# A change to a kernel

A Trainium2 kernel in raw Bass. Each change is traced through the code before it is run; then its result is given, and at the end why.

## The inputs

From the reference program:

~~~python
kernel_name = 'mk_gnn_ffn_d4_gnn_r16_95bd05'
~~~

The reference program's inputs, by name, type and shape:

~~~text
x: float32 [3125, 256]
src: int32 [50000]
dst: int32 [50000]
edge_attr_256: float32 [50000, 256]
L0_gnn_W_lin: float32 [256, 256]
L0_gnn_b_lin: float32 [256]
L0_gnn_W_gat: float32 [256, 256]
L0_gnn_attn_l: float32 [8, 32]
L0_gnn_attn_r: float32 [8, 32]
L0_gnn_gat_bias: float32 [256]
L0_ffn_router_w: float32 [32, 256]
L0_ffn_router_b: float32 [32]
L0_ffn_W1: float32 [32, 256, 64]
L0_ffn_b1: float32 [32, 64]
L0_ffn_W2: float32 [32, 64, 256]
L0_ffn_b2: float32 [32, 256]
L1_gnn_W1: float32 [256, 256]
L1_gnn_b1: float32 [256]
L1_gnn_W2: float32 [256, 256]
L1_gnn_b2: float32 [256]
L1_gnn_W3: float32 [256, 256]
L1_gnn_b3: float32 [256]
L1_gnn_W4: float32 [8, 256]
L1_gnn_b4: float32 [8]
L1_gnn_W5: float32 [8, 256]
L1_gnn_b5: float32 [8]
L1_ffn_Wr: float32 [256, 8]
L1_ffn_br: float32 [8]
L1_ffn_W1: float32 [8, 256, 512]
L1_ffn_b1: float32 [8, 512]
L1_ffn_W2: float32 [8, 512, 256]
L1_ffn_b2: float32 [8, 256]
L1_ffn_gamma: float32 [256]
L1_ffn_beta: float32 [256]
L2_gnn_W1: float32 [4, 256, 512]
L2_gnn_b1: float32 [4, 512]
L2_gnn_bn1_gamma: float32 [4, 512]
L2_gnn_bn1_beta: float32 [4, 512]
L2_gnn_W2: float32 [4, 512, 256]
L2_gnn_b2: float32 [4, 256]
L2_gnn_bn2_gamma: float32 [4, 256]
L2_gnn_bn2_beta: float32 [4, 256]
L2_ffn_Wg: float32 [256, 8]
L2_ffn_bg: float32 [8]
L2_ffn_bias: float32 [8]
L2_ffn_W1: float32 [8, 256, 512]
L2_ffn_b1: float32 [8, 512]
L2_ffn_W2: float32 [8, 512, 256]
L2_ffn_b2: float32 [8, 256]
L3_gnn_W: float32 [256, 256]
L3_gnn_att_src: float32 [8, 32]
L3_gnn_att_dst: float32 [8, 32]
L3_gnn_bias: float32 [256]
L3_gnn_ln_gamma: float32 [256]
L3_gnn_ln_beta: float32 [256]
L3_ffn_attention_mask: float32 [8, 1, 1, 256]
L3_ffn_wr: float32 [256, 1]
L3_ffn_br: float32 [1]
L3_ffn_w1: float32 [256, 1024]
L3_ffn_b1: float32 [1024]
L3_ffn_w2: float32 [1024, 256]
L3_ffn_b2: float32 [256]
~~~

## The kernel

This version passes the check below. Parts that the changes do not touch are left out, as marked.

~~~python
from contextlib import ExitStack, contextmanager
import numpy as np
import concourse.bass as bass
from concourse import mybir
F32 = mybir.dt.float32
I32 = mybir.dt.int32
U32 = mybir.dt.uint32
BF16 = mybir.dt.bfloat16
U16 = mybir.dt.uint16
ALU = mybir.AluOpType
ACT = mybir.ActivationFunctionType
AX = mybir.AxisListType
ENGINE = mybir.EngineType
N, E, D = 3125, 50000, 256
P = 125
T = N // P
EP = 128
CS = -(-E // EP)
# ... lines 19 to 21 left out
QUAD = 4
RING = 64
LOOPS = CS // RING
S = -(-(CS + T - 1) // QUAD) * QUAD
TAIL = S - LOOPS * RING
BANKS = 8
RUNS = 16
RC = -(-CS // RUNS)
C = RUNS * RC
RUN = RC * EP
# ... lines 32 to 37 left out
EH = TH * H
WINDOW = 2 * 128 - H
EDGE_COLS = 512
# ... lines 41 to 46 left out
UNIT = 5
# ... lines 48 to 50 left out
STRIP_COLS = (T + 1) * STRIP
STRIP_SLOTS = 8
# ... lines 53 to 60 stand in the diff
class Tools:
    def __init__(self, steps, loads=()):
        self.steps, self.loads = steps, loads
class Steps:
    def __init__(self, eng, sem):
        self.eng, self.sem, self.n, self.i, self.per = eng, sem, 0, None, 0
# ... lines 67 to 73 left out
    def wait(self, n=None):
# ... lines 75 to 88 left out
class Stage:
    def __init__(self, nc, g, name):
        self.nc, self.g, self.name, self.ctx, self.taken = nc, g, name, ExitStack(), []
# ... lines 92 to 97 left out
    def sb(self, name, shape, dt=F32):
        return self.ctx.enter_context(self.nc.sbuf_tensor(f"{self.name}_{name}", shape, dt))
# ... lines 100 to 105 left out
    def sems(self, name, n):
        return [self.sem(f"{name}{i}") for i in range(n)]
    def gathers(self, n, count, first=0):
        numbers = range(first, first + n)
        got = [self.g.gather_sems[i] for i in numbers], [self.g.gathered[i] for i in numbers]
        for k, i in enumerate(numbers):
            self.g.gathered[i] += 16 * (count[k] if isinstance(count, list) else count)
        return got
    def dram(self, name, shape, dt=F32):
        return self.nc.dram_tensor(f"{self.name}_{name}", shape, dt, kind="Internal").ap()
# ... lines 116 to 135 left out
    last = T // GRP - 1
# ... lines 137 to 145 left out
    last = T // GRP - 1
# ... lines 147 to 186 left out
        first = st.sb("first", [1, CS])
# ... lines 188 to 204 left out
        last = st.sb("last", [P, C])
# ... lines 206 to 223 left out
        x_in, small_in, win_in, rows_in = st.sem("x_in"), st.sem("small_in"), st.sem("win_in"), st.gathers(4, 1)[0]
        tabs_out, tabs_in, made = st.sem("tabs_out"), st.sem("tabs_in"), st.sem("made")
        spread_first, summed, dv, steps_known = st.sem("spread_first"), st.sem("summed"), st.sem("dv"), st.sem("steps_known")
# ... lines 227 to 399 left out
def norm_stats(nc, g, name, values=None):
# ... lines 401 to 428 left out
            def _(act):
                act.wait_ge(var_ready, 1)
                act.activation(sd[:], var[:], ACT.Sqrt, bias=eps[:]).then_inc(sd_ready, 1)
def sum_rows(nc, g, name, table, acc):
    with Stage(nc, g, name) as st:
        rows = st.sb("rows", [EP, RING, D])
        hot, part = hots(nc, g, st)
        landed, hot_ready, summed, added = (st.sem(n) for n in ("landed", "hot_ready", "summed", "added"))
        rows_in, before = ring_gathers(st)
        with st.block() as block:
            @block.gpsimd
            def _(pool):
                gather_chunks(pool, g, table, rows, rows_in, summed)
            @block.sync
            def _(sp):
                def quad(s, j):
                    if chunks_in(s, j):
                        wait_for_rows(sp, rows_in, before, s, j)
                        sp.sem_inc(landed, chunks_in(s, j))
                for_quads(sp, quad)
            @block.vector
            def _(v):
                v.sem_inc(added, BANKS)
                for_quads_ahead(v, lambda s, j: make_hot(v, g, hot, s, j, hot_ready),
                                lambda s, j: add_parts(nc, v, g, acc, part, D, s, j, summed, added))
            @block.tensor
            def _(pe):
                multiply_steps(nc, pe, g, hot, part, rows, D, hot_ready, added, landed, summed)
# ... lines 457 to 466 left out
        acc = st0.sb("acc", [P, T, D])
        ring = st0.sb("ring", [128, UNITS_HELD, 3, UNIT * P])
# ... lines 469 to 481 left out
                def _(sp):
                    load_layer(sp, A, 0, w1, w2, cols, w_in)
                    for q in range(UNITS_HELD):
                        load_adjacency(sp, g, adj, ring, 0, 0, q)
                    sp.wait_ge(w_in, 48)
# ... lines 487 to 503 left out
    last = T // GRP - 1
# ... lines 505 to 546 left out
        summed, turn_ready, z_done, z_out = (st.sem(n) for n in ("summed", "turn_ready", "z_done", "z_out"))
# ... lines 548 to 671 left out
        hid_ready, turned, put = (st.sem(n) for n in ("hid_ready", "turned", "put"))
# ... lines 673 to 706 left out
def to_first_edges(pool, g, ready, by, values, done):
    for t in range(T):
# ... lines 709 to 715 stand in the diff
            firsts = st.sb("firsts", [EP, C, H])
            block_in = st.sb("block_in", [EP, 4, RUNS * H])
            tp = [st.ps(f"tp{j}", [128, 512]) for j in range(4)]
            firsts_in, block_ready, turned, put, gated = (st.sem(n) for n in ("firsts_in", "block_ready", "turned", "put", "gated"))
            by_run = firsts[:].rearrange("p (r c) h -> p c r h", r=RUNS)
            with st.block() as block:
# ... lines 722 to 727 stand in the diff
                    for c in range(RC):
# ... lines 729 to 734 stand in the diff
                        pe.wait_ge(block_ready, c + 1)
                        if c >= 4:
                            pe.wait_ge(put, c - 3)
                        pe.transpose(tp[c % 4][:, 0:EP], block_in[:, c % 4, :], g.ident[0:EP, 0:EP]).then_inc(turned, 1)
                @block.vector
                def _(v):
                    v.tensor_scalar(gate[:], g.border[:], -1.0, 1.0, ALU.mult, ALU.add).then_inc(gated, 1)
                    for c in range(RC):
                        v.wait_ge(turned, c + 1)
# ... lines 744 to 751 stand in the diff
        hot = st.sb("hot", [P, AHEAD, 2, BC])
# ... lines 753 to 755 left out
        hot_ready, looked_up, picked, added, put, mixed, extra_in = (
            st.sem(n) for n in ("hot_ready", "looked_up", "picked", "added", "put", "mixed", "extra_in"))
        places_in = st.sems("places_in", LOADS)
        ring.rows_in, ring.before = ring_gathers(st)
        more = st.sb("more", [128, RUN]) if extra is not None else None
        with st.block() as block:
            @block.sync
            def _(sp):
                if extra is not None:
                    sp.dma_start(more[:], extra).then_inc(extra_in, 16)
# ... lines 766 to 772 left out
            def _(pool):
                if extra is not None:
# ... lines 775 to 780 stand in the diff
                    n, j = u // GROUP, u % GROUP
# ... lines 782 to 812 left out
            def _(pe):
# ... lines 814 to 820 left out
                def add_tiles(u):
# ... lines 822 to 825 left out
                    pe.matmul(joined[b % 2][:, 0:BC], g.of_head[0:EH, (RUNS - 1 - r) * H:(RUNS - 1 - r) * H + 128], pick[:, u % AHEAD, :],
                              start=(r == 0), stop=(r == RUNS - 1)).then_inc(added, 1)
                look_up(0)
                for u in range(UNITS_ALL):
# ... lines 830 to 836 stand in the diff
        rows = st.sb("rows", [1, 4, 128])
# ... lines 838 to 842 left out
        first = st.sb("first", [128, RUN]) if out_b is None else None
        ways = [(out_f[:], gate[:, 0:RUN], values[:])]
        ends_at = [out_f[:, RUN - 1:RUN]]
        if out_b is None:
            ends_at = [first[:, RUN - 1:RUN]]
        else:
            ways.append((out_b[:, ::-1], gate[:, RUN:0:-1], values[:, ::-1]))
# ... lines 850 to 855 stand in the diff
                for n, has in enumerate((g.has_border, g.has_border_back)):
                    if op == "max":
                        q.mark(v.tensor_scalar(gates[:, n:n + 1], has[:], -BIG, None, ALU.mult))
# ... lines 859 to 883 left out
            def _(pe):
                pe.wait_ge(ends, 1)
                for n, end in enumerate(ends_at):
                    for m, c in enumerate((end, gates[:, n:n + 1])):
                        pe.transpose(rp[0:1, (2 * n + m) * 128:(2 * n + m + 1) * 128], c, g.ident[:]).then_inc(turned, 1)
# ... lines 889 to 913 stand in the diff
                q.mark(v.scalar_tensor_tensor(logit[:], logit[:], slope, logit[:], ALU.mult, ALU.max))
            q.wait()
        def second(v, q):
# ... lines 917 to 921 left out
        def third(v, q):
            q.then(v.tensor_scalar(gate[:], g.border[:], -1.0, 1.0, ALU.mult, ALU.add))
        def fourth(v, q):
            q.then(v.tensor_tensor(fwd[:], fwd[:], bwd[:], ALU.add))
# ... lines 926 to 944 stand in the diff
                        if m >= 4:
                            pe.wait_ge(put, m - 3)
                        pe.transpose(tp[m % 4][:, 0:128], x[:, c * EP:(c + 1) * EP], g.ident[:]).then_inc(turned, 1)
                @block.vector
                def _(v):
# ... lines 950 to 953 left out
                    if mean is not None:
# ... lines 955 to 967 stand in the diff
            st.sem(n) for n in ("hot_ready", "weight_ready", "msg_ready", "summed", "added"))
        cleared = st.sem("cleared")
        if edge is not None:
            feats_t, result, kept_in = edge
            ef = st.sb("ef", [128, SLOTS, KD, EDGE_COLS])
            own = st.ps("own", [128, 512])
            ef_in = st.sems("ef_in", SLOTS)
            projected, own_put, own_out = st.sem("projected"), st.sem("own_put"), st.sem("own_out")
            ef_v = feats_t.rearrange("(k p) e -> p k e", p=128)
        with st.block() as block:
            @block.scalar
            def _(act):
# ... lines 980 to 984 left out
                for c in range(0, CS, QUAD):
# ... lines 986 to 989 left out
                    if c >= RING:
                        act.wait_ge(summed, c + n - 1 - RING + T)
                    act.activation(rows[:, c % RING:c % RING + n, D:], weight[:, c:c + n, :], ACT.Copy).then_inc(weight_ready, 1)
                if edge is not None:
                    for b in range(put, LOOPS + 1):
# ... lines 995 to 1001 stand in the diff
                def step(s, j):
                    make_hot(v, g, hot, s, j, hot_ready)
# ... lines 1004 to 1010 stand in the diff
# ... lines 1011 to 1016 left out
            def _(pe):
                def project(s, j):
# ... lines 1019 to 1023 left out
                    else:
                        pe.wait_ge(ef_in[slot], s * (16 * QUADS // SLOTS // RING) + 16 * (q // SLOTS + 1))
                        units = [(q, 0, EDGE_COLS)]
                    if q == 0:
                        pe.wait_ge(own_put, LOOPS if isinstance(s, int) else s // RING)
                    for r, lo, n in units:
                        for k in range(KD):
                            mm = pe.matmul(own[:, 0:n], g.edge_proj[:, k, (RUNS - 1 - r) * H:(RUNS - 1 - r) * H + 128], ef[:, slot, k, lo:lo + n],
                                           start=(r == 0 and k == 0), stop=(r == RUNS - 1 and k == KD - 1))
                    mm.then_inc(projected, 1)
# ... lines 1034 to 1051 stand in the diff
                    sp.dma_start(result[:, LOOPS * EDGE_COLS:], kept_in[:, LOOPS * EDGE_COLS:]).then_inc(own_out, 16)
                    sp.wait_ge(own_out, 32)
def attention_in(nc, g, name, lin, w, att, feat, ends, table, el):
    with Stage(nc, g, name) as st:
# ... lines 1056 to 1071 left out
        kept = st.sem("kept")
        (sent,), (before,) = st.gathers(1, T)
# ... lines 1074 to 1091 left out
            def _(pool):
                to_first_edges(pool, g, ends_ready, 2, ends[:, :, H:], sent)
# ... lines 1094 to 1177 left out
def gat(nc, g, A):
    norm_stats(nc, g, "gat_norm")
    with Stage(nc, g, "gat") as st0:
# ... lines 1181 to 1198 stand in the diff
            z = st.sb("z", [P, GRP, D])
# ... lines 1200 to 1202 left out
                def _(sp):
                    sp.dma_start(bias[:], spread(A["L0_gnn_gat_bias"])).then_inc(b_in, 16)
# ... lines 1205 to 1216 left out
def gat_loops(nc, g, A):
    norm_stats(nc, g, "loops_norm")
    with Stage(nc, g, "loops") as st0:
        table = st0.dram("table", (N, D))
        el = st0.sb("el", [P, 2, EH])
        ends = st0.sb("ends", [P, T, 2 * H])
        with Stage(nc, g, "loops_feat") as st:
            feat = st.sb("feat", [P, T, D])
            attention_in(nc, g, "loops_in", None, A["L3_gnn_W"],
                         [a.rearrange("h d -> (h d)") for a in (A["L3_gnn_att_src"], A["L3_gnn_att_dst"])], feat, ends, table, el)
# ... lines 1227 to 1238 stand in the diff
            own, most, edge_scale, own_scale, den = (st.sb(n, [P, T, H]) for n in ("own", "most", "edge_scale", "own_scale", "den"))
# ... lines 1240 to 1242 left out
            with st.block() as block:
                @block.sync
                def _(sp):
                    sp.dma_start(bias[:], spread(A["L3_gnn_bias"])).then_inc(b_in, 16)
                    for t in range(0, T, GRP):
                        sp.dma_start(feat[:, t:t + GRP, :], table.rearrange("(t p) d -> p t d", p=P)[:, t:t + GRP, :]).then_inc(feat_in, 16)
                @block.scalar
                def _(act):
                    act.wait_ge(before_exp, 1)
                    act.activation(edge_scale[:], edge_scale[:], ACT.Exp).then_inc(exps, 1)
                    act.activation(own_scale[:], own_scale[:], ACT.Exp).then_inc(exps, 1)
# ... lines 1254 to 1280 left out
def add_normed(nc, g, name, values, gamma, beta):
    with Stage(nc, g, name) as st:
# ... lines 1283 to 1285 left out
        with st.block() as block:
            @block.sync
            def _(sp):
                sp.dma_start(gb[:, 0, :], spread(gamma)).then_inc(c_in, 16)
                sp.dma_start(gb[:, 1, :], spread(beta)).then_inc(c_in, 16)
            @block.vector
            def _(v):
                q = Steps(v, dv)
                v.wait_ge(c_in, 32)
                with q.loop(T // GRP, GRP + 3) as i:
                    x = g.x[:, at(i, GRP), :]
                    for j in range(GRP):
                        t = i * GRP + j
                        q.mark(v.tensor_scalar(z[:, j, :], values[:, bass.ds(t, 1), 0:D].rearrange("p t d -> p (t d)"), g.mean[:, bass.ds(t, 1)],
                                               g.rstd[:, bass.ds(t, 1)], ALU.subtract, ALU.mult))
                    q.wait()
# ... lines 1302 to 1310 stand in the diff
        own_in = st.sems("own_in", RING // 2 // QUAD)
# ... lines 1312 to 1314 left out
        with st.block() as block:
            @block.scalar
            def _(act):
                for c in range(0, CS, QUAD):
                    n = min(QUAD, CS - c)
                    if c >= RING:
                        act.wait_ge(summed, c + n - 1 - RING + T)
                    act.activation(rows[:, c % RING:c % RING + n, D], mean[:, c:c + n], ACT.Copy).then_inc(msg_ready, 1)
                    for k in range(c, c + n):
                        act.wait_ge(mixed, k + 1)
# ... lines 1325 to 1345 stand in the diff
                        v.tensor_tensor(rows[:, k:k + n, 0:D], rows[:, k:k + n, 0:D], own[:, k % OWN:k % OWN + n, :], ALU.add).then_inc(mixed, n)
# ... lines 1347 to 1351 left out
            def _(pe):
                def quad(s, j):
                    for k, slot in enumerate(load_steps(nc, ENGINE.PE, g.slot_of, s + j, QUAD, RING - 1), j):
# ... lines 1355 to 1361 left out
                        pe.matmul(part[k % BANKS][:, 0:D + 1], hot[:, k % BANKS, :], rows[:, bass.ds(slot, 1), :].rearrange("p a d -> p (a d)"),
                                  start=True, stop=True).then_inc(summed, 1)
                for_quads(pe, quad)
def edge_gat(nc, g, A):
    norm_stats(nc, g, "edge_norm")
    with Stage(nc, g, "edge") as st0:
# ... lines 1368 to 1385 stand in the diff
        w1 = st.sb("w1", [128, KD, D])
# ... lines 1387 to 1393 left out
        rows = st.sb("rows", [P, T, D])
# ... lines 1395 to 1399 left out
        w_in, made, proj_done, proj_ready, dv, normed, x_turned, x_t_ready, kept, e_done, e_out, out = (
            st.sem(n) for n in ("w_in", "made", "proj_done", "proj_ready", "dv", "normed", "x_turned", "x_t_ready", "kept", "e_done", "e_out", "out"))
        (sent,), (before,) = st.gathers(1, T)
# ... lines 1403 to 1419 left out
            def _(pool):
                to_first_edges(pool, g, e_out, 1, ends[:, :, H:], sent)
# ... lines 1422 to 1493 left out
        w_in, normed, turned, x_t_ready, done, taken, own_put, alone_put, bent, x_added, dv = (
            st.sem(n) for n in ("w_in", "normed", "turned", "x_t_ready", "done", "taken", "own_put", "alone_put", "bent", "x_added", "dv"))
# ... lines 1496 to 1498 left out
            def _(sp):
                sp.dma_start(w23[:, :, 0:D], A["L1_gnn_W2_t"].rearrange("(k p) n -> p k n", p=128)).then_inc(w_in, 16)
                sp.dma_start(w23[:, :, D:], A["L1_gnn_W3_t"].rearrange("(k p) n -> p k n", p=128)).then_inc(w_in, 16)
                sp.dma_start(w1[:], A["L1_gnn_W1_t"].rearrange("(k p) n -> p k n", p=128)).then_inc(w_in, 16)
                for n, v in enumerate((A["L1_gnn_b2"], A["L1_gnn_b3"], A["L1_gnn_b1"])):
                    sp.dma_start(b[:, n, :], spread(v)).then_inc(w_in, 16)
# ... lines 1505 to 1578 left out
        w_in, normed, turned, part_ready, kept, done, out = (
            st.sem(n) for n in ("w_in", "normed", "turned", "part_ready", "kept", "done", "out"))
        with st.block() as block:
            @block.sync
            def _(sp):
                if heads is not None:
                    sp.dma_start(w[:], heads).then_inc(w_in, 16)
                    sp.dma_start(b[:], spread(bias)).then_inc(w_in, 16)
# ... lines 1587 to 1639 left out
        hid_done, hid_ready, taken, put, dv = (st.sem(n) for n in ("hid_done", "hid_ready", "taken", "put", "dv"))
# ... lines 1641 to 1700 left out
        w_in, normed, turned, turn_ready, kept, done, out = (
            st.sem(n) for n in ("w_in", "normed", "turned", "turn_ready", "kept", "done", "out"))
# ... lines 1703 to 1764 left out
        dv, waited, gap_ready, exp_ready = (st.sem(n) for n in ("dv", "waited", "gap_ready", "exp_ready"))
# ... lines 1766 to 1799 left out
                def _(act):
                    act.wait_ge(gap_ready, 1)
                    act.activation(share[:, :, 1], share[:, :, 1], ACT.Exp).then_inc(exp_ready, 1)
# ... lines 1803 to 1807 left out
        before = st.sb("before", [P, P])
# ... lines 1809 to 1811 left out
        gate = st.sb("gate", [P, experts, T])
# ... lines 1813 to 1826 left out
        made, ready, counted, dv = (st.sem(n) for n in ("made", "ready", "counted", "dv"))
        with st.block() as block:
            @block.gpsimd
            def _(pool):
                pool.iota(pid[:], pattern=[[0, 1]], base=0, channel_multiplier=1, allow_small_or_imprecise_dtypes=True).then_inc(made, 1)
                pool.iota(starts[:], pattern=[[P, T]], base=0, channel_multiplier=0, allow_small_or_imprecise_dtypes=True).then_inc(made, 1)
                pool.iota(number[:], pattern=[[BODY_TILES, SEAT_BODIES], [1, 4]], base=0, channel_multiplier=0,
                          allow_small_or_imprecise_dtypes=True).then_inc(made, 1)
                pool.memset(ones[:], 1.0).then_inc(made, 1)
# ... lines 1836 to 1899 left out
            rows = st1.sb("rows", [P, T, D])
            logit = st1.sb("logit", [P, T, experts])
# ... lines 1902 to 1912 left out
                    def _(pool):
                        for n in range(top):
                            for t in range(T):
                                pool.indirect_dma_start(out=g.seats, out_offset=bass.IndirectOffsetOnAxis(ap=seat[:, n, t:t + 1], axis=0),
                                                        in_=rows[:, t, :], in_offset=None).then_inc(sent, 16)
                    @block.sync
                    def _(sp):
                        sp.wait_ge(g.weights_in, g.weights_due)
                        sp.wait_ge(sent, before + 16 * top * T)
        expert_tiles(nc, g, f"{name}_ffn", expert_of, w1s, b1s, w2s, b2s, results, experts, hidden, HM, FB)
        seats_back(nc, g, f"{name}_back", seat, share, results, top, relu)
def expert_tiles(nc, g, name, expert_of, w1s, b1s, w2s, b2s, results, experts, hidden, HM, FB):
    BT = BODY_TILES
    with Stage(nc, g, name) as st:
        rows = st.sb("rows", [P, BT, D])
# ... lines 1928 to 1934 left out
        rows_in, y_out = st.sems("rows_in", BT), st.sems("y_out", BT)
# ... lines 1936 to 1943 left out
                def load(s, j):
                    sp.dma_start(rows[:, j:j + 1, :], by_tile[0][:, bass.ds(s + j, 1), :]).then_inc(rows_in[j], 16)
# ... lines 1946 to 2017 left out
def seats_back(nc, g, name, seat, share, results, top, relu):
    PLACES = 8
    with Stage(nc, g, name) as st:
        rows = st.sb("rows", [P, PLACES, D])
        added = st.sem("added")
        order = [(t, n) for t in range(T) for n in range(top)]
        rows_in, before = st.gathers(PLACES, [len(order[j::PLACES]) for j in range(PLACES)])
        with st.block() as block:
            @block.gpsimd
            def _(pool):
                for m, (t, n) in enumerate(order):
                    if m >= PLACES:
                        pool.wait_ge(added, m - PLACES + 1)
                    pool.indirect_dma_start(out=rows[:, m % PLACES, :], out_offset=None, in_=results,
                                            in_offset=bass.IndirectOffsetOnAxis(ap=seat[:, n, t:t + 1], axis=0)).then_inc(rows_in[m % PLACES], 16)
# ... lines 2033 to 2066 left out
            mean = st.sb("mean", [128, KD])
# ... lines 2068 to 2080 left out
            sp_ = st.ps("sp", [128, 512])
# ... lines 2082 to 2103 left out
                def _(act):
                    for n, x in enumerate((p, r, share)):
                        act.wait_ge(exp_in, n + 1)
                        act.activation(x[:], x[:], ACT.Exp).then_inc(exp_out, 1)
# ... lines 2108 to 2194 left out
        weight = st0.sb("weight", [P, T, 1])
        all_w = st0.sb("all_w", [P, N])
        y = st0.sb("y", [P, T, D])
        count = st0.sb("count", [P, 3, T])
        before = st0.sb("before", [P, P])
# ... lines 2200 to 2202 left out
            rows = st.sb("rows", [T, P])
# ... lines 2204 to 2208 left out
                def _(act):
                    act.dma_start(w1s[:], A["L3_ffn_w1"].rearrange("(k p) n -> p k n", p=128)).then_inc(w_in, 16)
                    act.dma_start(w2s[:], A["L3_ffn_w2"].rearrange("(f p) n -> p f n", p=128)).then_inc(w_in, 16)
                    act.dma_start(b1s[:], A["L3_ffn_b1_col"]).then_inc(w_in, 16)
                    act.dma_start(b2s[:], spread(A["L3_ffn_b2"])).then_inc(w_in, 16)
                    act.wait_ge(w_in, 64)
                @block.sync
                def _(sp):
                    sp.wait_ge(rows_ready, 1)
                    sp.dma_start(row_d.rearrange("(t p) -> t p", p=P), rows[:]).then_inc(row_out, 16)
                    sp.wait_ge(row_out, 16)
                    sp.dma_start(all_w[:], spread(row_d)).then_inc(row_in, 16)
                    sp.wait_ge(row_in, 16)
                @block.gpsimd
                def _(pool):
                    pool.iota(pid[:], pattern=[[0, 1]], base=0, channel_multiplier=1, allow_small_or_imprecise_dtypes=True).then_inc(made, 1)
                @block.tensor
                def _(pe):
                    pe.transpose(rp[:, 0:P], weight[:, :, 0], g.ident[0:P, 0:P]).then_inc(turned, 1)
# ... lines 2228 to 2274 left out
def chunks_in(s, j):
    if not isinstance(s, int):
# ... lines 2277 to 2283 stand in the diff
            pool.wait_ge(summed, min(c + QUAD - 1, CS - 1) - RING + T)
        pool.indirect_dma_start(out=rows[:, c % RING, 0:D], out_offset=None, in_=table,
                                in_offset=bass.IndirectOffsetOnAxis(ap=g.src_e[:, c:c + 1], axis=0),
                                ).then_inc(rows_in[c % RING // QUAD], 16)
def wait_for_rows(eng, rows_in, before, s, j):
    sem = j % RING // QUAD
    eng.wait_ge(rows_in[sem], (s + j // RING * RING) * (16 * QUAD // RING) + (before[sem] + 16 * chunks_in(s, j)))
# ... lines 2291 to 2296 left out
def add_parts(nc, v, g, acc, part, width, s, j, summed, added):
    held = len(part)
# ... lines 2299 to 2304 left out
def multiply_steps(nc, pe, g, hot, part, rows, width, hot_ready, added, ready, summed, then=None):
# ... lines 2306 to 2328 left out
def keep_source_ends(v, ready, count, ends, el, kept):
    v.wait_ge(ready, count)
    by_tile = el[:].rearrange("p k (t h) -> p k t h", h=H)
    v.memset(by_tile[:, 1, T // 2:, :], 0.0).then_inc(kept, 1)
    v.tensor_copy(by_tile[:, 0, :, :], ends[:, 0:T:2, 0:H]).then_inc(kept, 1)
    v.tensor_copy(by_tile[:, 1, 0:T // 2, :], ends[:, 1:T:2, 0:H]).then_inc(kept, 1)
    v.wait_ge(kept, 3)
class Ring:
# ... lines 2337 to 2342 stand in the diff
                                in_offset=bass.IndirectOffsetOnAxis(ap=g.src_e[:, c:c + 1], axis=0),
                                ).then_inc(ring.rows_in[c // QUAD], 16)
# ... lines 2345 to 2353 left out
def adjacency_steps(nc, g, A, lo_s, far_s, numbers, strip_of, end_of):
    J = 6
    PS = STRIP_STEPS // J
    with Stage(nc, g, "adj_steps") as st:
        first_i = st.sb("first_i", [1, CS], I32)
        first = st.sb("first", [1, CS])
# ... lines 2360 to 2373 left out
        count = st.sb("count", [EP, STRIP_COLS])
# ... lines 2375 to 2388 left out
        firsts_in, made, first_ready, spread_first, past_ready, summed, end_ready, end_turned = (
            st.sem(n) for n in ("firsts_in", "made", "first_ready", "spread_first", "past_ready", "summed", "end_ready", "end_turned"))
        steps_known, tabs_out, tabs_in, rows_ready, turned, put, dv = (
            st.sem(n) for n in ("steps_known", "tabs_out", "tabs_in", "rows_ready", "turned", "put", "dv"))
# ... lines 2393 to 2465 left out
                def keep(n, j, to):
                    v.wait_ge(turned, n * J + j + 1)
                    v.tensor_copy(to[:].rearrange("p (s j) -> p s j", j=J)[:, :, j], tp[(n * J + j) % 4][:, 0:PS]).then_inc(put, 1)
# ... lines 2469 to 2493 left out
def adjacency_counts(nc, g, adj, lo_s, far_s, numbers, strip_of, end_of):
    SETS, HALF, BODY = 4, STRIP_COLS // 2, 16
    PER_TILE, ACROSS = P // STRIP, STRIP_COLS // STRIP
    with Stage(nc, g, "adj_counts") as st:
# ... lines 2498 to 2504 left out
        put = st.sems("put", 2)
# ... lines 2506 to 2512 left out
        with st.block() as block:
# ... lines 2514 to 2542 left out
            def _(act):
                act.wait_ge(empty, 2)
                nothing = zeros[:].rearrange("p (b c) -> p b c", b=2)
                for w in range(STRIPS):
# ... lines 2547 to 2551 left out
                    held = part[:, w % SETS, :, 0:HALF]
# ... lines 2553 to 2557 left out
            def _(pool):
                for t in range(T):
                    pool.wait_ge(copied, PER_TILE * (t + 1))
                    own = tile[0:P, t % 2, t * P:(t + 1) * P]
                    pool.tensor_tensor(own, own, g.ident[0:P, 0:P], ALU.add).then_inc(mixed, 1)
            @block.sync
            def _(sp):
                for t in range(T):
                    sp.wait_ge(mixed, t + 1)
                    sp.dma_start(adj[t, :, :], tile[:, t % 2, 0:T * P]).then_inc(put[t % 2], 16)
                for n in range(2):
                    sp.wait_ge(put[n], 16 * len(range(n, T, 2)))
# ... lines 2570 to 2577 left out
def build(nc, A, out, layers):
    with ExitStack() as ctx:
# ... lines 2580 to 2586 left out
        def sb(name, shape, dt=F32):
            return ctx.enter_context(nc.sbuf_tensor(name, shape, dt))
# ... lines 2589 to 2592 left out
        g.src_e = sb("src_e", [EP, C], U32)
# ... lines 2594 to 2603 left out
        g.edge_proj = sb("edge_proj", [128, KD, WINDOW])
# ... lines 2605 to 2610 stand in the diff
        prepare(nc, g, A)
# ... lines 2612 to 2617 left out
                def _(sp):
                    out_tiles = out.rearrange("(t p) d -> p t d", p=P)
                    for t in range(0, T, GRP):
                        sp.dma_start(out_tiles[:, t:t + GRP, :], g.x[:, t:t + GRP, :]).then_inc(stored, 16)
                    sp.wait_ge(stored, 16 * (T // GRP))
# ... lines 2623 to 2635 left out
    rows = [np.concatenate(take([f"L2_gnn_{m}1{n}", f"L2_gnn_{m}2{n}"]), 2) for m, n in (("b", ""), ("bn", "_gamma"), ("bn", "_beta"))]
# ... lines 2637 to 2641 left out
    for n, rows in (("L0_ffn_b1", 64), ("L2_ffn_b1", 128), ("L3_ffn_b1", 128)):
# ... lines 2643 to 2652 left out
    A = {n: nc.dram_tensor(n + "_in", v.shape, mybir.dt.from_np(v.dtype), kind="ExternalInput").ap()
         for n, v in arrays.items()}
# ... lines 2655 to 2658 left out
~~~

## The check

Each version is built for the chip and then run in the instruction-level simulator with its race detector on. The run must end, and the outputs must be finite and agree with the reference within bounds. A version can fail by a data race, a semaphore race, a deadlock, NaN or inf, wrong values, a read of memory that it has not written, or a refusal by the build. The simulator fills memory that was never written with NaN and refuses most reads of bytes that still belong to an earlier tile. The race detector takes semaphore waits and drains, with what follows from them, as order. Queue order serves between TensorE's matmuls and transposes, except in the row-tile case below; on another engine it does not order a compute instruction's write after an earlier compute instruction's read, whatever the distance. It also counts as data races, when nothing orders them, two engines on one PSUM bank and 32-partition quadrant, reads included; two matmuls from different row tiles of one tiling mode into one bank and quadrant; and two Pool instructions in which different Q7 cores both read or both write the same 16 partitions, the cores being counted from each operand's start partition. A wait on an engine's compute instruction covers its earlier compute instructions. Most reads of SBUF or PSUM bytes last written under another tensor's name are refused, padding included.

## Change 1, to the kernel above

~~~diff
--- before.py
+++ after.py
@@ -53,8 +53,11 @@
 UNITS_HELD = T // UNIT
 BIG = 1e30
 EPS = 1e-5
+EARLY_AT = {c: m * QUAD for m, c in enumerate(range(RING, CS, 2 * QUAD))}
+EARLY_CHUNKS = [c for q in EARLY_AT for c in range(q, q + QUAD)]
 assert TAIL % QUAD == 0 and RUNS * H == 128 and RC % GRP == 0 and T % GRP == 0
 assert STRIP_STEPS >= CS + STRIPS - 1 and STRIPS <= 128
+assert EARLY_CHUNKS[-1] < CS and RING // QUAD % 2 == 0
 assert CS - LOOPS * RING < TAIL and T + 2 * QUAD < RING
 class Core:
     pass
@@ -709,7 +712,7 @@
         pool.wait_ge(ready, by * (t + 1))
         pool.indirect_dma_start(out=g.first_rows, out_offset=bass.IndirectOffsetOnAxis(ap=g.first_row[:, t:t + 1], axis=0),
                                 in_=values[:, t, :], in_offset=None).then_inc(done, 16)
-def edge_dst(nc, g, name, filled):
+def edge_dst(nc, g, name, filled, ahead):
     with Stage(nc, g, name) as st0:
         gate = st0.sb("gate", [128, RUN + 1])
         with Stage(nc, g, f"{name}_put") as st:
@@ -722,6 +725,9 @@
                 @block.sync
                 def _(sp):
                     sp.dma_start(firsts[:], g.first_rows[0:EPAD, :].rearrange("(p c) h -> p c h", p=EP)).then_inc(firsts_in, 16)
+                @block.gpsimd
+                def _(pool):
+                    ahead.gather(pool, 8)
                 @block.scalar
                 def _(act):
                     act.wait_ge(firsts_in, 16)
@@ -729,6 +735,7 @@
                         if c >= 4:
                             act.wait_ge(turned, c - 3)
                         act.activation(block_in[:, c % 4, :].rearrange("p (r h) -> p r h", h=H), by_run[:, c, :, :], ACT.Copy).then_inc(block_ready, 1)
+                    ahead.keep(act, 8)
                 @block.tensor
                 def _(pe):
                     for c in range(RC):
@@ -744,8 +751,8 @@
                         v.tensor_copy(filled[:, c * EP:(c + 1) * EP], tp[c % 4][:, 0:EP]).then_inc(put, 1)
                     v.wait_ge(gated, 1)
                     v.wait_ge(put, RC)
-        segment_scans(nc, g, f"{name}_fill", filled, gate, "add", filled, None)
-def edge_logits(nc, g, name, el, logit, table, ring, extra=None):
+        segment_scans(nc, g, f"{name}_fill", filled, gate, "add", filled, None, (ahead, 10))
+def edge_logits(nc, g, name, el, logit, table, ring, ahead, extra=None):
     UNITS_ALL, AHEAD, GROUP, LOADS = BLOCKS * RUNS, 3, 4, 3
     with Stage(nc, g, name) as st:
         places = st.sb("places", [P, LOADS, GROUP, 2, BC], BF16)
@@ -775,6 +782,10 @@
                     pool.wait_ge(extra_in, 16)
                     pool.tensor_tensor(logit[:], logit[:], more[:], ALU.add).then_inc(mixed, 1)
                 gather_first(pool, g, table, ring)
+                ahead.gather(pool, 115 if extra is not None else 125)
+            @block.scalar
+            def _(act):
+                ahead.keep(act, 115 if extra is not None else 125)
             @block.vector
             def _(v):
                 def make_hots(u):
@@ -830,7 +841,7 @@
                     if u + 1 < UNITS_ALL:
                         look_up(u + 1)
                     add_tiles(u)
-def segment_scans(nc, g, name, values, gate, op, out_f, out_b):
+def segment_scans(nc, g, name, values, gate, op, out_f, out_b, beside):
     inner, outer, empty = (ALU.add, ALU.max, -BIG) if op == "max" else (ALU.mult, ALU.add, 0.0)
     with Stage(nc, g, name) as st:
         gates = st.sb("gates", [128, 2])
@@ -850,6 +861,14 @@
             ends_at.append(out_b[:, 0:1])
         n_ways = len(ways)
         with st.block() as block:
+            @block.gpsimd
+            def _(pool):
+                ahead, count = beside
+                ahead.gather(pool, count)
+            @block.scalar
+            def _(act):
+                ahead, count = beside
+                ahead.keep(act, count)
             @block.vector
             def _(v):
                 q = Steps(v, dv)
@@ -889,25 +908,29 @@
                 pe.wait_ge(carried, 1)
                 for n in range(n_ways):
                     pe.matmul(cp[:, n:n + 1], carry[0:1, n, :], g.ones[0:1, :], start=True, stop=True).then_inc(spread_out, 1)
-def edge_weights(nc, g, name, logit, weight, slope=None, mean=None, top=False):
+def edge_weights(nc, g, name, logit, weight, ahead, slope=None, mean=None, top=False):
     with Stage(nc, g, name) as st0:
         gate = st0.sb("gate", [128, RUN + 1])
         fwd = st0.sb("fwd", [128, RUN])
         bwd = st0.sb("bwd", [128, RUN])
-        def step(tag, body):
+        def step(tag, body, count):
             with Stage(nc, g, f"{name}_{tag}") as st:
                 dv, before_exp, exps = st.sem("dv"), st.sem("before_exp"), st.sem("exps")
                 with st.block() as block:
+                    @block.gpsimd
+                    def _(pool):
+                        ahead.gather(pool, count)
                     @block.vector
                     def _(v):
                         q = Steps(v, dv)
                         body(v, q)
                         v.sem_inc(before_exp, 1)
-                    if tag == "exp":
-                        @block.scalar
-                        def _(act):
+                    @block.scalar
+                    def _(act):
+                        if tag == "exp":
                             act.wait_ge(before_exp, 1)
                             act.activation(logit[:], logit[:], ACT.Exp).then_inc(exps, 1)
+                        ahead.keep(act, count)
         def first(v, q):
             q.mark(v.tensor_scalar(gate[:], g.border[:], -BIG, None, ALU.mult))
             if slope is not None:
@@ -926,19 +949,26 @@
             q.then(v.tensor_tensor(fwd[:], fwd[:], logit[:], ALU.subtract))
             q.then(v.reciprocal(fwd[:], fwd[:]))
             q.then(v.tensor_tensor(logit[:], logit[:], fwd[:], ALU.mult))
-        step("leaky", first)
-        segment_scans(nc, g, f"{name}_max", logit, gate, "max", fwd, bwd)
-        step("exp", second)
+        step("leaky", first, 3)
+        segment_scans(nc, g, f"{name}_max", logit, gate, "max", fwd, bwd, (ahead, 15))
+        step("exp", second, 6)
         if mean is not None:
-            step("gates", third)
-            segment_scans(nc, g, f"{name}_sum", logit, gate, "add", fwd, bwd)
-            step("divide", fourth)
+            step("gates", third, 1)
+            segment_scans(nc, g, f"{name}_sum", logit, gate, "add", fwd, bwd, (ahead, 15))
+            step("divide", fourth, 12)
         with Stage(nc, g, f"{name}_turn") as st:
             tp = [st.ps(f"tp{j}", [EP, 512]) for j in range(4)]
             turned, put, dv = st.sem("turned"), st.sem("put"), st.sem("dv")
             blocks = [(x, n, c) for c in range(RC) for n, x in enumerate((logit, bwd) if top else (logit,))]
             wv = weight[:].rearrange("p (r c) w -> p c r w", r=RUNS)
             with st.block() as block:
+                @block.gpsimd
+                def _(pool):
+                    ahead.gather(pool, 8)
+                @block.scalar
+                def _(act):
+                    ahead.keep(act, 8)
+                    ahead.all_kept(act)
                 @block.tensor
                 def _(pe):
                     for m, (x, n, c) in enumerate(blocks):
@@ -955,13 +985,14 @@
                         q = Steps(v, dv)
                         q.then(v.tensor_reduce(mean[:], weight[:], AX.X, ALU.add))
                         q.then(v.tensor_scalar(mean[:], mean[:], 1.0 / H, None, ALU.mult))
-def sum_heads(nc, g, name, table, ring, weight, acc, edge=None):
+def sum_heads(nc, g, name, ring, weight, acc, ahead, edge=None):
     WH = weight.shape[2]
     PARTS_HELD = BANKS // 2 if edge is not None else BANKS
     SLOTS, LAST = 4, RUN - LOOPS * EDGE_COLS
     QUADS = RING // QUAD
+    LEAD = 5
     with Stage(nc, g, name) as st:
-        rows, rows_in, before = ring.rows, ring.rows_in, ring.before
+        rows, loaded = ring.rows, st.sems("loaded", RING // QUAD // 2)
         hot = st.sb("hot", [EP, BANKS, P])
         part = [st.ps(f"part{j}", [P, 512]) for j in range(PARTS_HELD)]
         hot_ready, weight_ready, msg_ready, summed, added = (
@@ -995,7 +1026,7 @@
                         keep_own(b)
             @block.gpsimd
             def _(pool):
-                gather_chunks(pool, g, table, rows, rows_in, summed, RING)
+                ahead.gather_rest(pool, ring, summed)
             @block.vector
             def _(v):
                 by_head = "p c (h d) -> p c h d"
@@ -1004,7 +1035,7 @@
                     n = chunks_in(s, j)
                     if n:
                         v.wait_ge(weight_ready, chunks_by(s, j + n - 1) // QUAD if n == QUAD and not isinstance(s, int) else -(-chunks_by(s, j + n - 1) // QUAD))
-                        wait_for_rows(v, rows_in, before, s, j)
+                        ahead.wait_for_rows(v, loaded, ring, s, j)
                     if n:
                         k = j % RING
                         msg = rows[:, k:k + n, 0:D].rearrange(by_head, h=H)
@@ -1034,18 +1065,24 @@
                 if edge is not None:
                     pe.sem_inc(projected, SLOTS)
                 multiply_steps(nc, pe, g, hot, part, rows, D + WH, hot_ready, added, msg_ready, summed, project if edge is not None else None)
-            if edge is not None:
-                @block.sync
-                def _(sp):
-                    with sp.Fori(0, LOOPS) as i:
-                        for q in range(QUADS):
-                            sp.wait_ge(projected, i * QUADS + q + 1)
-                            sp.dma_start(ef[:, q % SLOTS, :, :], ef_v[:, :, bass.ds(i * EDGE_COLS + q * RUN, EDGE_COLS)]).then_inc(ef_in[q % SLOTS], 16)
-                    for q in range(RUNS // 2):
-                        sp.wait_ge(projected, LOOPS * QUADS + q + 1)
+            @block.sync
+            def _(sp):
+                def load_feats(n):
+                    q = n % QUADS
+                    sp.wait_ge(projected, n + 1)
+                    if n < LOOPS * QUADS:
+                        sp.dma_start(ef[:, n % SLOTS, :, :], ef_v[:, :, n // QUADS * EDGE_COLS + q * RUN:][:, :, 0:EDGE_COLS]).then_inc(ef_in[n % SLOTS], 16)
+                    else:
                         for a in range(2):
                             lo = (2 * q + a) * RUN + LOOPS * EDGE_COLS
-                            sp.dma_start(ef[:, q % SLOTS, :, a * LAST:(a + 1) * LAST], ef_v[:, :, lo:lo + LAST]).then_inc(ef_in[q % SLOTS], 16)
+                            sp.dma_start(ef[:, n % SLOTS, :, a * LAST:(a + 1) * LAST], ef_v[:, :, lo:lo + LAST]).then_inc(ef_in[n % SLOTS], 16)
+                ahead.ready(sp, loaded, ring)
+                for n in range(LOOPS * QUADS + RUNS // 2):
+                    if edge is not None:
+                        load_feats(n)
+                    c = (n + LEAD) * QUAD
+                    ahead.load(sp, ring, c, summed, loaded)
+                if edge is not None:
                     sp.wait_ge(own_put, LOOPS)
                     sp.dma_start(result[:, 0:LOOPS * EDGE_COLS], kept_in[:, 0:LOOPS * EDGE_COLS]).then_inc(own_out, 16)
                     sp.wait_ge(own_put, LOOPS + 1)
@@ -1181,18 +1218,19 @@
         table = st0.dram("table", (N, D))
         logit = st0.sb("logit", [128, RUN])
         el = st0.sb("el", [P, 2, EH])
+        ahead = Ahead(g, st0, "gat", table)
         with Stage(nc, g, "gat_feat") as st:
             feat = st.sb("feat", [P, T, D])
             ends = st.sb("ends", [P, T, 2 * H])
             attention_in(nc, g, "gat_in", (A["L0_gnn_W_lin"], A["L0_gnn_b_lin"]), A["L0_gnn_W_gat"],
                          [a.rearrange("h d -> (h d)") for a in (A["L0_gnn_attn_l"], A["L0_gnn_attn_r"])], feat, ends, table, el)
-            edge_dst(nc, g, "gat_dst", logit)
+            edge_dst(nc, g, "gat_dst", logit, ahead)
         ring = Ring(nc, g, st0, "ring", D + H)
-        edge_logits(nc, g, "gat_logits", el, logit, table, ring)
+        edge_logits(nc, g, "gat_logits", el, logit, table, ring, ahead)
         weight = st0.sb("weight", [EP, C, H])
-        edge_weights(nc, g, "gat_weights", logit, weight, slope=0.2)
+        edge_weights(nc, g, "gat_weights", logit, weight, ahead, slope=0.2)
         acc = st0.sb("acc", [P, T, D + H])
-        sum_heads(nc, g, "gat_sum", table, ring, weight, acc, (A["edge_attr_t"], g.edge_own, logit))
+        sum_heads(nc, g, "gat_sum", ring, weight, acc, ahead, (A["edge_attr_t"], g.edge_own, logit))
         with Stage(nc, g, "gat_out") as st:
             bias = st.sb("bias", [P, D])
             share = st.sb("share", [P, T, H])
@@ -1227,12 +1265,13 @@
         ring = Ring(nc, g, st0, "ring", D + 2 * H)
         weight = st0.sb("weight", [EP, C, 2 * H])
         with Stage(nc, g, "loops_soft") as st:
+            ahead = Ahead(g, st, "loops", table)
             logit = st.sb("logit", [128, RUN])
-            edge_dst(nc, g, "loops_dst", logit)
-            edge_logits(nc, g, "loops_logits", el, logit, table, ring)
-            edge_weights(nc, g, "loops_weights", logit, weight, slope=0.2, top=True)
+            edge_dst(nc, g, "loops_dst", logit, ahead)
+            edge_logits(nc, g, "loops_logits", el, logit, table, ring, ahead)
+            edge_weights(nc, g, "loops_weights", logit, weight, ahead, slope=0.2, top=True)
         acc = st0.sb("acc", [P, T, D + 2 * H])
-        sum_heads(nc, g, "loops_sum", table, ring, weight, acc)
+        sum_heads(nc, g, "loops_sum", ring, weight, acc, ahead)
         with Stage(nc, g, "loops_join") as st:
             feat = st.sb("feat", [P, T, D])
             feat_in = st.sem("feat_in")
@@ -1302,9 +1341,9 @@
                     q.then(v.tensor_tensor(z[:], z[:], over_tiles(gb[:, 0, :]), ALU.mult))
                     q.then(v.tensor_tensor(z[:], z[:], over_tiles(gb[:, 1, :]), ALU.add))
                     q.then(v.tensor_tensor(x, x, z[:], ALU.add))
-def sum_edges(nc, g, name, table, ring, feats, mean, acc):
+def sum_edges(nc, g, name, ring, feats, mean, acc, ahead):
     with Stage(nc, g, name) as st:
-        rows, rows_in, before = ring.rows, ring.rows_in, ring.before
+        rows, loaded = ring.rows, st.sems("loaded", RING // QUAD // 2)
         own = st.sb("own", [EP, RING // 2, D])
         hot, part = hots(nc, g, st)
         hot_ready, mixed, msg_ready, summed, added = (st.sem(n) for n in ("hot_ready", "mixed", "msg_ready", "summed", "added"))
@@ -1325,21 +1364,23 @@
                         act.activation(rows[:, k % RING, 0:D], rows[:, k % RING, 0:D], ACT.Copy, scale=mean[:, k:k + 1]).then_inc(msg_ready, 1)
             @block.gpsimd
             def _(pool):
-                gather_chunks(pool, g, table, rows, rows_in, summed, RING)
+                ahead.gather_rest(pool, ring, summed)
             @block.sync
             def _(sp):
+                ahead.ready(sp, loaded, ring)
                 for c in range(0, CS, QUAD):
                     n = min(QUAD, CS - c)
                     if c >= OWN:
                         sp.wait_ge(mixed, c + n - OWN)
                     sp.dma_start(own[:, c % OWN:c % OWN + n, :], feats_v[:, c:c + n, :]).then_inc(own_in[c % OWN // QUAD], 16)
+                    ahead.load(sp, ring, c + 2 * QUAD, summed, loaded)
             @block.vector
             def _(v):
                 def step(s, j):
                     make_hot(v, g, hot, s, j, hot_ready)
                     n = chunks_in(s, j)
                     if n:
-                        wait_for_rows(v, rows_in, before, s, j)
+                        ahead.wait_for_rows(v, loaded, ring, s, j)
                         v.wait_ge(own_in[j % OWN // QUAD], s * 16 // OWN + (16 * (j // OWN) + 16))
                     if n:
                         k = j % RING
@@ -1368,18 +1409,19 @@
         table = st0.dram("table", (N, D))
         mean = st0.sb("mean", [EP, C])
         ring = Ring(nc, g, st0, "ring", D + 1)
+        ahead = Ahead(g, st0, "edge", table)
         with Stage(nc, g, "edge_soft") as st1:
             proj = st1.sb("proj", [128, KD, 2 * H])
             ends = st1.sb("ends", [P, T, 2 * H])
             el = st1.sb("el", [P, 2, EH])
             logit = st1.sb("logit", [128, RUN])
             edge_in(nc, g, A, proj, ends, table, el)
-            edge_dst(nc, g, "edge_dst", logit)
-            edge_logits(nc, g, "edge_logits", el, logit, table, ring, g.edge_own)
+            edge_dst(nc, g, "edge_dst", logit, ahead)
+            edge_logits(nc, g, "edge_logits", el, logit, table, ring, ahead, g.edge_own)
             weight = st1.sb("weight", [EP, C, H])
-            edge_weights(nc, g, "edge_weights", logit, weight, mean=mean)
+            edge_weights(nc, g, "edge_weights", logit, weight, ahead, mean=mean)
         acc = st0.sb("acc", [P, T, D + 1])
-        sum_edges(nc, g, "edge_sum", table, ring, A["edge_attr_256"], mean, acc)
+        sum_edges(nc, g, "edge_sum", ring, A["edge_attr_256"], mean, acc, ahead)
         edge_out(nc, g, A, acc)
 def edge_in(nc, g, A, proj, ends, table, el):
     with Stage(nc, g, "edge_in") as st:
@@ -2277,7 +2319,7 @@
         return QUAD
     return max(0, min(QUAD, CS - (s + j)))
 def ring_gathers(st):
-    return st.gathers(RING // QUAD, [sum(min(QUAD, CS - c) for c in range(n * QUAD, CS, RING)) for n in range(RING // QUAD)])
+    return st.gathers(RING // QUAD, [sum(min(QUAD, CS - c) for c in range(n * QUAD, CS, RING) if c not in EARLY_AT) for n in range(RING // QUAD)])
 def gather_chunks(pool, g, table, rows, rows_in, summed, first=0):
     for c in range(first, CS):
         if c >= RING and c % QUAD == 0:
@@ -2337,6 +2379,57 @@
     def __init__(self, nc, g, st, name, width):
         self.rows = st.sb(f"{name}_rows", [EP, RING, width])
         self.rows_in = self.before = None
+class Ahead:
+    HELD, FIRST, CHUNKS = 8, EARLY_AT, EARLY_CHUNKS
+    def __init__(self, g, st, name, table):
+        self.g, self.table, self.taken, self.put = g, table, 0, 0
+        self.held = st.sb(f"{name}_held", [EP, self.HELD, D])
+        counts = [len(self.CHUNKS[k::self.HELD]) for k in range(self.HELD)]
+        self.arrived, self.arrived_before = st.gathers(self.HELD, counts, 16)
+        self.kept, self.kept_before = st.gathers(self.HELD, counts, 16 + self.HELD)
+    def gather(self, pool, count):
+        for m in range(self.taken, min(self.taken + count, len(self.CHUNKS))):
+            k = m % self.HELD
+            if m >= self.HELD:
+                pool.wait_ge(self.kept[k], self.kept_before[k] + 16 * (m // self.HELD))
+            c = self.CHUNKS[m]
+            pool.indirect_dma_start(out=self.held[:, k, :], out_offset=None, in_=self.table,
+                                    in_offset=bass.IndirectOffsetOnAxis(ap=self.g.src_e[:, c:c + 1], axis=0),
+                                    ).then_inc(self.arrived[k], 16)
+            self.taken += 1
+    def keep(self, act, count):
+        for m in range(self.put, min(self.put + count, len(self.CHUNKS))):
+            k = m % self.HELD
+            act.wait_ge(self.arrived[k], self.arrived_before[k] + 16 * (m // self.HELD + 1))
+            act.dma_start(self.g.pre[m, :, :], self.held[:, k, :]).then_inc(self.kept[k], 16)
+            self.put += 1
+    def all_kept(self, eng):
+        assert self.taken == self.put == len(self.CHUNKS), (self.taken, self.put, len(self.CHUNKS))
+        for k in range(self.HELD):
+            eng.wait_ge(self.kept[k], self.kept_before[k] + 16 * len(self.CHUNKS[k::self.HELD]))
+    def ready(self, eng, loaded, ring):
+        for k in range(0, RING // QUAD, 2):
+            eng.wait_ge(ring.rows_in[k], ring.before[k] + 16 * QUAD)
+            eng.sem_inc(loaded[k // 2], 16)
+    def load(self, eng, ring, c, summed, loaded):
+        if c in self.FIRST:
+            eng.wait_ge(summed, c + QUAD - 1 - RING + T)
+            m, k = self.FIRST[c], c % RING
+            eng.dma_start(ring.rows[:, k:k + QUAD, 0:D], self.g.pre[m:m + QUAD, :, :].rearrange("c p d -> p c d")).then_inc(loaded[k // (2 * QUAD)], 16)
+    def wait_for_rows(self, eng, loaded, ring, s, j):
+        k = j % RING // QUAD
+        if k % 2 == 0:
+            eng.wait_ge(loaded[k // 2], s * 16 // RING + 16 * (1 + j // RING))
+        else:
+            wait_for_rows(eng, ring.rows_in, ring.before, s, j)
+    def gather_rest(self, pool, ring, summed):
+        for q in range(RING, CS, QUAD):
+            if q not in self.FIRST:
+                pool.wait_ge(summed, min(q + QUAD - 1, CS - 1) - RING + T)
+                for c in range(q, min(q + QUAD, CS)):
+                    pool.indirect_dma_start(out=ring.rows[:, c % RING, 0:D], out_offset=None, in_=self.table,
+                                            in_offset=bass.IndirectOffsetOnAxis(ap=self.g.src_e[:, c:c + 1], axis=0),
+                                            ).then_inc(ring.rows_in[c % RING // QUAD], 16)
 def gather_first(pool, g, table, ring):
     for c in range(RING):
         pool.indirect_dma_start(out=ring.rows[:, c, 0:D], out_offset=None, in_=table,
@@ -2605,6 +2698,7 @@
         g.lookup = nc.dram_tensor("lookup", (BLOCKS * RUNS, 2, BC), BF16, kind="Internal").ap()
         g.edge_own = nc.dram_tensor("edge_own", (128, RUN), F32, kind="Internal").ap()
         g.first_rows = nc.dram_tensor("first_rows", (EPAD + N, H), F32, kind="Internal").ap()
+        g.pre = nc.dram_tensor("pre", (len(EARLY_CHUNKS), EP, D), F32, kind="Internal").ap()
         g.seats = nc.dram_tensor("seats", (SEATS, D), F32, kind="Internal").ap()
         g.mean = sb("mean", [P, T])
         g.rstd = sb("rstd", [P, T])
~~~

### Trace

1. Hunks in order.
 - Constants: `EARLY_AT`, `EARLY_CHUNKS` and an assert.
 - `edge_dst`: new Pool block and ACT tail, 8 chunks; its scan gets `(ahead, 10)`.
 - `edge_logits`: Pool and ACT, 115 or 125 chunks.
 - `segment_scans`: new Pool and ACT blocks.
 - `edge_weights`: counts 3, 15, 6, 1, 15, 12, 8, then `all_kept`.
 - `sum_heads`: new `loaded` semaphores, unrolled SP loop, `gather_rest` on Pool.
 - `gat`, `gat_loops`, `edge_gat`: create `Ahead`.
 - `sum_edges`: the same replacement, with SP loads beside `own`.
 - `ring_gathers`: early quads no longer counted.
 - `Ahead`: SBUF `held`, semaphores 16-23 and 24-31, DRAM `pre`.

2. Constants. CS = 391, C = 400, RUN = 3200, LOOPS = 6, S = 416, TAIL = 32. `range(64, 391, 8)` gives 64, 72, ..., 384, which is 41 quads and 164 chunks; the last chunk is 387 < 391. Ring slot pairs: c % 64 is a multiple of 8, so early quads use exactly the even quad slots 0, 2, ..., 14, and odd slots keep the gathers.

3. Do the counts reach 164? In `gat` and `gat_loops`: 8+10+125+3+15+6 = 167, clipped by `min`. In `edge_gat`: 8+10+115+3+15+6+1+15 = 173, clipped. `range` is evaluated before `self.taken` moves, and later calls are empty. The assert in `all_kept` holds.

4. `held` reuse. For m = 0..7 Pool does not wait. At m = 8 it waits `kept[0]` ≥ before+16, which is raised by the ACT store of m = 0 in the preceding block. ACT waits `arrived[k]` ≥ before+16*(m//8+1). Middle m = 100: k = 4, ACT waits before+208, and thirteen gathers (m = 4, ..., 100) have used that semaphore. Last m = 163: k = 3, 16*21, and `CHUNKS[3::8]` has 21 entries. The next gather into a slot needs its store complete, so only one DMA is in flight per semaphore. ACT in the exp step first waits `before_exp`, and the vector body shown does not depend on Pool. There is no cycle.

5. DRAM `pre`. ACT writes `pre[m]`; `all_kept` waits for the complete totals on ACT in the turn block, before the next stage's SP reads. Across layers, SP's reads complete through `loaded`, which the vector engine waits on in the sum stage, long before the next layer's stores. Every chunk 0..163 is written under the name `pre` before it is read. `held` in `gat_loops` is freed after `all_kept`, so no DMA touches the freed bytes.

6. Is `table` complete when the first gather runs in `edge_dst_put`, earlier than before? The completion waits for the table stores in `attention_in` and `edge_in` are among the lines left out. Each `Stage` owns its store semaphores, and these gathers come after it has exited.

7. `loaded` values. `ready` waits `ring.rows_in[k]` ≥ before+64 for even k, matching four gathers from `gather_first`, then adds 16. Vector, first pass: s = 0, j = 0 waits 16. At s = 64, j = 0: 64*16//64+16 = 32, which is `ready` plus the load of c = 64. Tail s = 384, j = 0: 96+16 = 112, meaning `ready` plus six loads (64, 128, ..., 384). The index is quad//2 in the waits and k//8 in `load`, giving the same 0..7. Odd quads still use `ring.before` and their complete gather counts; quad 388 has three chunks and `chunks_in` gives 48.

8. Can a load overwrite live rows? `load` waits `summed` ≥ c+3-64+25, the threshold `gather_chunks` used. At c = 64 that is 28: chunk 3 has passed its last possible step. Vector and ACT changes to a row reach PE through `msg_ready`, and PE's `summed` orders SP. The load writes columns 0:D, while ACT writes D: in `sum_heads`. The source `c p d -> p c d` is a [128,4,256] view matching the destination, and partitions stay in dim 0.

9. SP in `sum_heads`. n runs 0..103, c = 4n+20, so n = 11 loads 64 and n = 91 loads 384. Old `ef` addresses were i*512+q*3200; the new ones are the same, with n%4 equal to q%4, and wait n+1. Could waiting on `summed` starve `ef`? At n = 11 the wait is 28, seven quads of steps, while `ef` quads 0..11 are already issued. Generally 4n-16 needs quads to n-5, with features through n and early rows through quad n+4. Vector blocked on quad i needs SP at n = i-5, hence projections through i-9 and summed 4i-36, both several quads behind. This leaves room for the vector's lookahead. At the tail n ≥ 96, `load` does nothing.

10. SP in `sum_edges`. c = 56 issues load 64, waiting `summed` 28 and `mixed` 28. Vector at chunk x needs SP at x-8, which needs `mixed` x-36 and `summed` x-36. Neither needs chunk x. The last load, 384, is at c = 376.

11. `gather_rest`: q = 68 waits 32, q = 388 waits 390-39 = 351; it handles only odd slots, so it never meets SP's writes.

12. `ring_gathers` is also called by `sum_rows`, whose `gather_chunks` issues every chunk from 0. If `sum_rows` runs before a later ring user, the even entries of `g.gathered` would fall short and `ready` would pass early, a race. No printed line calls `sum_rows`; the L2 code shown around `load_adjacency` reads adjacency instead. Any callers would be in lines left out, so this stays a risk, not a finding.

13. Semaphore indices up to 31 need `g.gather_sems` of 32; its definition is left out. `first=0` was already a parameter, which suggests other ranges existed.

14. Space. `held` adds 8192 bytes per partition. In `gat_loops` the shown tiles at the weights stage are ring 69632, weight 25600, gate+fwd+bwd 38404, logit 12800, held 8192, el and ends about 2500: about 157100 in all. That leaves about 55700 of about 212800 for the persistent tiles, whose list is partly left out; `x` and one RUN-wide border would take about 38400. The total cannot be closed.

15. Weighing. No printed line yields a fault. The riskiest new access is SP's load into `ring.rows` over live chunks, closed by `eng.wait_ge(summed, c + QUAD - 1 - RING + T)`. The remaining doubts are a live `sum_rows`, the number of gather semaphores, and space. The forecast is a pass.

Verdict before the run: it passes the check (chance of passing: 72 in 100).

### Result

The version passed the check. It also gave the right result on a Trainium2 chip.

## Why change 1 passed

A near version failed with a data race:

~~~text
RaceCondition: Single-core race (core 0)
READ(loops_ring_rows) without proper synchronization with prior op WRITE(loops_ring_rows) that updates loops_sum_loaded0 to 32, but this READ only waited on loops_sum_loaded0 >= 16 since its last clear or decrement (3314 increments before that are not counted). The prior op is SDMA packets on HWDGE queue of SP (qSPDynamicHW) engines 0,1,2,3,4,5,6,7,8,9,10,11,12,13,14,15 (#970 on engine 0).
[cut]
~~~

From that version to this one:

~~~diff
--- before.py
+++ after.py
@@ -2420,5 +2420,5 @@
         k = j % RING // QUAD
         if k % 2 == 0:
-            eng.wait_ge(loaded[k // 2], s // RING * 16 + 16 * (1 + j // RING) if isinstance(s, int) else s * 16 // RING + 16)
+            eng.wait_ge(loaded[k // 2], s * 16 // RING + 16 * (1 + j // RING))
         else:
             wait_for_rows(eng, ring.rows_in, ring.before, s, j)
~~~

The weakest place is the wait in `Ahead.wait_for_rows`. `step` uses `k = j % RING`, so `j` may run past the ring while `s` is still the loop's value. The next ring's rows then need one more increment.

Line that keeps it: `s * 16 // RING + 16 * (1 + j // RING)`. At `s = 0`, `j = 64` it asks for 32: 16 from `ready` and 16 from the SP load of chunk 64. Each further trip adds 16.

The near version used `s * 16 // RING + 16` when `s` was not an int, which drops `j // RING` there. For an int `s` that is a multiple of `RING` the two forms agree. Its message fits: the write takes `loops_sum_loaded0` to 32, and the read waited only for 16. The reader is not named; it is likely the vector engine's `msg` multiply at `j = 64`. The body of `for_quads_ahead` is left out, but that `j` reaches 64 there follows from the diff and from `loops_sum_loaded0` in the message: for an `s` that is not an int the two forms differ only in `16 * (j // RING)`.

The deciding rule comes from the message and the check's description: a read must be ordered after the write, by a wait for the value the write produces or by what follows from other waits or drains. The Trainium skill adds that a DMA's data is all landed only at its full increment of 16.

In the other direction, `eng.wait_ge(summed, c + QUAD - 1 - RING + T)` holds each load until its slot is finished: 28 for chunk 64.

The trace in hindsight. Steps 7 and 8 decided it. Step 7 has correct values but ran the wait at `j = 0` only, and so missed the `j // RING` term on which the near version failed.

Step 10 is false in "Vector at chunk x needs SP at x-8": that holds for `rows`, but the `own_in` wait needs SP at c = x, behind `mixed` x-28 and possibly `summed` x-32. Its conclusion that neither needs chunk x stands.

Steps 6, 12, 13 and 14 rest on left-out lines: the table stores, any callers of `sum_rows`, the number of gather semaphores, and space. The pass settles these for the build and this run.

To carry over. When a semaphore wait is computed from a loop base plus an offset that can run past the ring, evaluate it at an offset beyond the ring size inside the loop, as well as at offset 0.
